# A change to a kernel

A Trainium2 kernel in raw Bass. Each change is traced through the code before it is run; then its result is given, and at the end why.

## The inputs

From the reference program:

~~~python
kernel_name = 'mk_xattn_ffn_d2_seqx_r8_daf3b9'
~~~

The reference program's inputs, by name, type and shape:

~~~text
x: float32 [16, 64, 512]
ctx_4096: float32 [16, 64, 512]
L0_xattn_Wq: float32 [512, 4096]
L0_xattn_Wk: float32 [512, 1024]
L0_xattn_Wv: float32 [512, 1024]
L0_xattn_Wo: float32 [4096, 512]
L0_xattn_q_norm_w: float32 [128]
L0_xattn_k_norm_w: float32 [128]
L0_ffn_gate_qweight: int32 [64, 1376]
L0_ffn_gate_scales: float32 [4, 1376]
L0_ffn_gate_qzeros: int32 [4, 172]
L0_ffn_gate_g_idx: int32 [512]
L0_ffn_up_qweight: int32 [64, 1376]
L0_ffn_up_scales: float32 [4, 1376]
L0_ffn_up_qzeros: int32 [4, 172]
L0_ffn_up_g_idx: int32 [512]
L0_ffn_down_qweight: int32 [172, 512]
L0_ffn_down_scales: float32 [10, 512]
L0_ffn_down_qzeros: int32 [10, 64]
L0_ffn_down_g_idx: int32 [1376]
L1_ffn_W_org: float32 [512, 512]
L1_ffn_lora_down: float32 [8, 512, 64]
L1_ffn_lora_up: float32 [8, 64, 512]
L1_ffn_lora_keys: float32 [8, 128]
L1_ffn_Wq: float32 [128, 512]
~~~

## The kernel

This version passes the check below. Parts that the changes do not touch are left out, as marked.

~~~python
from contextlib import ExitStack
import concourse.bass as bass
from concourse import mybir
F32 = mybir.dt.float32
F32R = mybir.dt.float32r
BF16 = mybir.dt.bfloat16
I32 = mybir.dt.int32
ALU = mybir.AluOpType
ACT = mybir.ActivationFunctionType
AX = mybir.AxisListType.X
P = 128
HI, LO = 0, 1
# ... lines 13 to 23 left out
def run_steps(step, total, after=None):
    for j in range(total):
        step(Step(0, j))
        if after is not None:
            after(j)
def block_kernel(nc, a, out, stop=None):
    x, ctx_in = a["x"], a["ctx_4096"]
    Wq, Wk, Wv, Wo = (a[f"L0_xattn_{n}"] for n in ("Wq", "Wk", "Wv", "Wo"))
    B, T, D = x.shape
    HD = a["L0_xattn_q_norm_w"].shape[0]
    KVH = Wk.shape[1] // HD
    G = Wq.shape[1] // HD // KVH
    KT = D // P
    PAIRS = B * T // P
    UNITS = KVH * PAIRS
    QW = G * HD
    QKV = QW + 2 * HD
    RMS_EPS, LN_EPS = 1e-6, 1e-5
    F = a["L0_ffn_gate_qweight"].shape[1]
    GG = a["L0_ffn_gate_scales"].shape[0]
# ... lines 44 to 49 stand in the diff
    assert (T, D, HD, G, PAIRS, KVH, QW, EXP * RANK) == (64, 512, 128, 4, 8, 8, 512, 512)
    x_t = x.rearrange("(q b) t d -> q (b t) d", b=2)
    ctx_t = ctx_in.rearrange("(q b) t d -> q (b t) d", b=2)
    out_t = out.rearrange("(q b) t d -> q (b t) d", b=2)
    root = ExitStack()
    with root:
        def sb(name, shape, dt, scope=root):
            return scope.enter_context(nc.sbuf_tensor(name, shape, dt))
        def sem(name):
            return root.enter_context(nc.semaphore(name))
        def sems(name, n):
            return [sem(f"{name}{k}") for k in range(n)]
        bank = [root.enter_context(nc.psum_tensor(f"bank{k}", [P, 512], F32)) for k in range(8)]
        acc = sb("acc", [P, PAIRS, D], F32)
        ident = sb("ident", [P, P], F32)
# ... lines 65 to 80 left out
        s0b = ExitStack()
# ... lines 82 to 90 left out
        aoT = sb("aoT", [P, 2, G, 2, T], F32R, s0b)
        ssq = sb("ssq", [P, 6], F32, s0b)
        msq = sb("msq", [P, 6], F32, s0b)
        rms = sb("rms", [P, 6], F32, s0b)
        nmax = sb("nmax", [P, 4], F32, s0b)
        psum_row = sb("psum_row", [P, 4], F32, s0b)
        rsum = sb("rsum", [P, 4], F32, s0b)
# ... lines 98 to 140 stand in the diff
            with ExitStack() as place:
# ... lines 142 to 147 stand in the diff
        qS = at(112096, "qS", [P, 2, 2, D], F32R)
        vS = at(120288, "vS", [P, 2, KT, 4, T], F32R)
        xn3 = at(128480, "xn3", [P, D], F32)
        qhl = at(132128, "qhl", [P, 2, D], F32R)
        pr = at(136224, "pr", [P, 2 * KT, D], F32)
        pmT = at(152608, "pmT", [P, 3, 2, D], F32R)
# ... lines 154 to 164 left out
        up = at(67040, "up", [P, 2, KT, D], F32R)
# ... lines 166 to 189 left out
        s_wqkv_hi, s_wqkv = sem("s_wqkv_hi"), sem("s_wqkv")
        s_wo_hi, s_wo = sem("s_wo_hi"), sem("s_wo")
        s_tc, s_tx = sem("s_tc"), sem("s_tx")
        s_chi, s_clo, s_xhi, s_xlo = sem("s_chi"), sem("s_clo"), sem("s_xhi"), sem("s_xlo")
        s_q, s_kv, s_t, s_s, s_pt, s_pv, s_o = (sem(f"s_{n}") for n in ("q", "kv", "t", "s", "pt", "pv", "o"))
        s_qsq, s_ksq, s_qT, s_kT, s_vhi, s_exp, s_phi, s_aohi = (
            sem(f"s_{n}") for n in ("qsq", "ksq", "qT", "kT", "vhi", "exp", "phi", "aohi"))
        s_qms, s_kms, s_qn, s_kn, s_vlo, s_max, s_plo, s_pn, s_aolo, s_acc = (
# ... lines 198 to 202 left out
        STEPS0 = UNITS + 4
# ... lines 204 to 206 left out
        def sp_first(sp):
            sp.dma_start(wqk[:, 0:1], a["L0_xattn_q_norm_w"].rearrange("(d o) -> d o", o=1)).then_inc(s_nw, 16)
            sp.dma_start(wqk[:, 1:2], a["L0_xattn_k_norm_w"].rearrange("(d o) -> d o", o=1)).then_inc(s_nw, 16)
            def qkv_piece(g, kt, freed):
                wait(sp, s_wqkv, freed)
                rows, slot = slice(kt * P, (kt + 1) * P), kt % 2
                sp.dma_start(wqkv_raw[:, slot, 0:QW], Wq[rows, g * QW:(g + 1) * QW]).then_inc(s_wqkv_in[slot], 16)
                sp.dma_start(wqkv_raw[:, slot, QW:QW + HD], Wk[rows, g * HD:(g + 1) * HD]).then_inc(s_wqkv_in[slot], 16)
                sp.dma_start(wqkv_raw[:, slot, QW + HD:QKV], Wv[rows, g * HD:(g + 1) * HD]).then_inc(s_wqkv_in[slot], 16)
# ... lines 216 to 228 stand in the diff
                if p == 3:
                    qkv_piece(0, 0, 0)
                if p == 5:
                    qkv_piece(0, 1, 0)
            wo_piece(0, 0, 0)
            wo_piece(0, 1, 0)
# ... lines 235 to 244 stand in the diff
            if p < PAIRS:
                b = bank[CTX_BANK[p]]
# ... lines 247 to 263 left out
        def pe_first(pe):
            pe.wait_ge(s_const, 4)
            first = Step(0, 0)
            for p in range(PAIRS + 1):
# ... lines 268 to 272 left out
                if p == 8:
                    pe.wait_ge(s_clo, 4)
# ... lines 275 to 281 stand in the diff
            return st.j == 0
        def query_projection(pe, st):
            p, par, _ = unit(st, 0)
            if p == 0:
                pe.wait_ge(s_wqkv, group_count(st, 0))
            wait(pe, s_qn, st.done(1))
# ... lines 288 to 291 left out
            mm.then_inc(s_q, 1)
        def key_projection(pe, st):
            p, par, _ = unit(st, 0)
# ... lines 295 to 303 left out
        def pe_step0(st):
# ... lines 305 to 319 left out
            if st.has(1, UNITS):
                pe.wait_ge(s_qT, st.done(1))
                pe.wait_ge(s_kT, st.done(1))
                wait(pe, s_exp, st.done(2, 4))
                for b in range(2):
                    for hp in range(2):
                        n = b * 2 + hp
# ... lines 327 to 332 stand in the diff
                for n in range(4):
                    mm = pe.transpose(b_pt[:, n * P:(n + 1) * P], prob[:, n, :], ident[:, :])
                mm.then_inc(s_pt, 1)
            if st.has(3, UNITS):
                p, par, _ = unit(st, 3)
                if p == 0:
                    pe.wait_ge(s_wo, group_count(st, 3))
                pe.wait_ge(s_aolo, st.done(3))
                wait(pe, s_acc, st.done(4))
                for h in range(G):
                    for n, (l, r) in enumerate(PASSES):
# ... lines 344 to 349 stand in the diff
                pe.wait_ge(s_vlo, st.done(2))
                wait(pe, s_aolo, st.done(3))
                for b in range(2):
                    for n, (l, r) in enumerate(PASSES):
# ... lines 354 to 458 left out
        def dve_step0(st):
            dve = nc.vector
            if st.has(3, UNITS):
                dve.wait_ge(s_aohi, st.done(3))
                dve.tensor_tensor(aoT[:, LO, :, :, :], b_pv[:, :].rearrange("p (b h t) -> p h b t", b=2, h=G),
                                  aoT[:, HI, :, :, :].bitcast(F32), ALU.subtract).then_inc(s_aolo, 1)
            if st.has(4, UNITS):
                p, _, _ = unit(st, 4)
                dve.wait_ge(s_o, st.done(4))
                dve.tensor_tensor(acc[:, p, :], b_o[:, :], acc[:, p, :], ALU.add).then_inc(s_acc, 1)
            if st.has(1, UNITS):
                _, _, par = unit(st, 1)
# ... lines 471 to 482 stand in the diff
                                  rms[:, 0:4].unsqueeze(2).to_broadcast([P, G, HD]), ALU.mult).then_inc(s_qn, 1)
                dve.wait_ge(s_ksq, st.done(0))
                wait(dve, s_rk, st.done(1))
                dve.tensor_reduce(ssq[:, 4:6], ksq[:, :, :], AX, ALU.add).then_inc(s_red, 1)
                dve.wait_ge(s_red, st.done(0, 2))
                dve.tensor_scalar(msq[:, 4:6], ssq[:, 4:6], 1.0 / HD, RMS_EPS, ALU.mult, ALU.add).then_inc(s_kms, 1)
# ... lines 489 to 538 left out
        def pool_first(pool):
            for p in range(PAIRS + 1):
# ... lines 541 to 545 left out
                elif n >= 0:
                    pool.wait_ge(s_wqkv_hi, n + 1)
                    pool.tensor_tensor(wqkv[:, 0, LO, n, :], wqkv_raw[:, n % 2, :], wqkv[:, 0, HI, n, :].bitcast(F32),
# ... lines 549 to 558 stand in the diff
            if st.has(0, UNITS):
                pool.wait_ge(s_qms, st.done(0))
                wait(pool, s_qn, st.done(1))
                pool.tensor_tensor(rms[:, 0:4], msq[:, 0:4], half_neg[:, 0:4], ALU.pow).then_inc(s_rq, 1)
# ... lines 563 to 568 stand in the diff
            n = which * PAIRS + p
            dve.bn_stats(stat[:, n % 16, :], acc[:, p, :]).then_inc(s_bn, 1)
            dve.wait_ge(s_bn, 2 * n + 1)
            dve.bn_aggr(mv[:, which, p, :], stat[:, n % 16, :]).then_inc(s_bn, 1)
            dve.wait_ge(s_bn, 2 * n + 2)
            dve.tensor_scalar(mv[:, which, p, 1:2], mv[:, which, p, 1:2], LN_EPS, None, ALU.add).then_inc(s_stat, 1)
        def ln_power(pool, which, p):
            pool.wait_ge(s_stat, which * PAIRS + p + 1)
            pool.tensor_tensor(rstd[:, which, p:p + 1], mv[:, which, p, 1:2], half_neg[:, 0:1], ALU.pow).then_inc(s_rstd, 1)
        def ln_apply(dve, which, p, to):
# ... lines 579 to 754 stand in the diff
            for t in ts:
                if f == 0 and half == 1:
                    pe.wait_ge(s_y2, t + 1)
                for k, (l, r) in enumerate(PASSES):
                    mm = pe.matmul(f_d[t][:, :], hT[0:w, l, t * P:(t + 1) * P], wd[0:w, f, r, :],
# ... lines 760 to 787 stand in the diff
            pe.wait_ge(s_xn, X2 * PAIRS + p + 1)
            if p == HP:
                pe.wait_ge(s_u, FT)
# ... lines 791 to 797 stand in the diff
        def tiles(b):
# ... lines 799 to 836 stand in the diff
                w = width(f)
# ... lines 838 to 843 stand in the diff
                        act.wait_ge(s_hval, n)
# ... lines 845 to 860 stand in the diff
            act.wait_ge(s_hval, n)
            act.activation(gact[0:w, :], f_g[0:w, :], ACT.Tanh, scale=0.5).then_inc(s_th, 1)
        def hidden_hi(act, n):
            w = width(n % FT)
            act.wait_ge(s_hval, n + 1)
# ... lines 866 to 970 stand in the diff
                    if n >= 1:
                        dve.wait_ge(s_hlo, n)
                    dve.tensor_tensor(hval[0:w, :], gact[0:w, :], f_u[0:w, :], ALU.mult).then_inc(s_hval, 1)
# ... lines 974 to 984 stand in the diff
                if n == FT + 1:
                    dve_values(dve, 0)
        def gate_times(dve, f):
            n, w = FT + f, width(f)
            dve.wait_ge(s_th, f + 1)
            dve.scalar_tensor_tensor(out=gact[0:w, :], in0=gact[0:w, :], scalar=1.0, in1=f_g[0:w, :],
                                     op0=ALU.add, op1=ALU.mult).then_inc(s_gact, 1)
# ... lines 992 to 1002 left out
        def x2_lo(dve, p):
            dve.tensor_tensor(x2_tile(LO, p), tiles(f_z[p % 2]), x2_tile(HI, p).bitcast(F32), ALU.subtract).then_inc(s_x2lo, 1)
# ... lines 1005 to 1021 left out
            sem(f"s_{n}") for n in ("s1", "m1", "e1", "r1", "n1", "t1", "p1", "p1l", "v1", "ve"))
# ... lines 1023 to 1028 left out
        CW = 256
# ... lines 1030 to 1087 left out
        def sp_l1x(sp):
# ... lines 1089 to 1093 left out
            def stack(n):
                q, b = divmod(n, 2)
                rows = slice(b * T, (b + 1) * T)
# ... lines 1097 to 1100 left out
                for part in (HI, LO):
                    to = slice(part * T, (part + 1) * T)
# ... lines 1103 to 1109 stand in the diff
                stack(2 * q)
                if 1 <= q < PAIRS - 1:
# ... lines 1112 to 1723 left out
        def pool_slot(pool, k):
            if 1 <= k <= TILES:
                t = k - 1
                pool.wait_ge(s_r1, t + 1)
                of, to = pr_of(t // KT)
# ... lines 1729 to 1761 left out
        s_out = sem("s_out")
        @block.sync
        def _(sp):
# ... lines 1765 to 1769 left out
        def _(pool):
# ... lines 1771 to 1776 stand in the diff
            pool_first(pool)
# ... lines 1778 to 1781 left out
        def _(pe):
# ... lines 1783 to 1787 left out
        def _(act):
# ... lines 1789 to 1793 left out
        def _(dve):
# ... lines 1795 to 1812 left out
~~~

## The check

Each version is built for the chip and then run in the instruction-level simulator with its race detector on. The run must end, and the outputs must be finite and agree with the reference within bounds. A version can fail by a data race, a semaphore race, a deadlock, NaN or inf, wrong values, a read of memory that it has not written, or a refusal by the build. The simulator fills memory that was never written with NaN and refuses most reads of bytes that still belong to an earlier tile.

## Change 1, to the kernel above

~~~diff
--- before.py
+++ after.py
@@ -44,6 +44,7 @@
     GD = a["L0_ffn_down_scales"].shape[0]
     FT = -(-F // P)
     HALF = B * T // 2
+    HP = PAIRS // 2
     EXP = a["L1_ffn_lora_down"].shape[0]
     RANK = a["L1_ffn_lora_down"].shape[2]
     KD = a["L1_ffn_Wq"].shape[0]
@@ -98,43 +99,12 @@
         s0c = ExitStack()
         xn0 = sb("xn0", [P, 2, D], F32, s0c)
         s0c.close()
-        s_raw = sb("s_raw", [P, 2 * F + D], F32, s0b)
         s0b.close()
         s0.close()
-        GATE, UP, DOWN = 0, F, 2 * F
-        ZS = 2 * F + D
         s1 = ExitStack()
         wd = sb("wd", [P, FT, 2, D], F32R, s1)
         x2T = sb("x2T", [P, 2, KT, HALF], F32R, s1)
         hT = sb("hT", [P, 2, HALF], F32R, s1)
-        zs = sb("zs", [P, 2, ZS], BF16, s1)
-        oh_gu = sb("oh_gu", [P, 2, D], BF16, s1)
-        oh_d = sb("oh_d", [P, F], BF16, s1)
-        pid = sb("pid", [P, 1], I32, s1)
-        shift = sb("shift", [P, 1], I32, s1)
-        grp_i = sb("grp_i", [P, 1], I32, s1)
-        grp = sb("grp", [P, 1], F32, s1)
-        s1a = ExitStack()
-        z_raw = sb("z_raw", [32, ZS // 8], I32, s1a)
-        z_int = sb("z_int", [32, ZS // 8, 8], I32, s1a)
-        s1a.close()
-        s1c = ExitStack()
-        below_wo = 2 * KT * PAIRS * 4 * T + 2 * QKV + 2 * D + 2 * 2 * KT * QKV
-        so_far = FT * 2 * D + 2 * KT * HALF + 2 * HALF + ZS + D + F // 2 + 4
-        sb("gap", [P, below_wo - so_far], F32, s1c)
-        idx_raw = sb("idx_raw", [P, 2 * D + F], I32, s1c)
-        idx_n = sb("idx_n", [P, F], F32, s1c)
-        s1c.close()
-        s1b = ExitStack()
-        packed = sb("packed", [P, 3, 512], I32, s1b)
-        nib = sb("nib", [P, 256], I32, s1b)
-        wint = sb("wint", [P, 256], F32, s1b)
-        wtmp = sb("wtmp", [P, 2, 256], F32, s1b)
-        xn2 = sb("xn2", [P, 2, D], F32, s1b)
-        wgu = sb("wgu", [P, FT, 2, 2, KT, P], F32R, s1b)
-        gact = sb("gact", [P, HALF], F32, s1b)
-        hval = sb("hval", [P, HALF], F32, s1b)
-        s1b.close()
         s1.close()
         S1_END = 34272
         def at(offset, name, shape, dt):
@@ -142,6 +112,19 @@
                 if offset > S1_END:
                     sb(f"to_{name}", [P, (offset - S1_END) // 4], F32, place)
                 return sb(name, shape, dt, place)
+        rows = at(215712, "rows", [P, 2, 2 * D], F32)
+        qch = at(223904, "qch", [P, 2, D], I32)
+        z_raw = at(228000, "z_raw", [P, 3, 8], I32)
+        idx_raw = at(228128, "idx_raw", [P, 2 * KT + FT], I32)
+        idx_n = at(228224, "idx_n", [P, 2 * KT + FT], F32)
+        idx = at(228320, "idx", [P, 2 * KT + FT], I32)
+        pid = at(228416, "pid", [P, 1], I32)
+        shift = at(228448, "shift", [P, 1], I32)
+        wload = at(103904, "wload", [P, 3, 3, D], F32)
+        xn2 = at(123936, "xn2", [P, HP, D], F32)
+        wgu = at(132128, "wgu", [P, FT, 2, 2, KT, P], F32R)
+        gact = at(222240, "gact", [P, HALF], F32)
+        hval = at(224288, "hval", [P, HALF], F32)
         cx = at(99808, "cx", [P, 2, D], F32)
         chl = at(103904, "chl", [P, 2, D], F32R)
         kS = at(108000, "kS", [P, 2, D], F32R)
@@ -216,13 +199,16 @@
             def wo_piece(g, h, freed):
                 wait(sp, s_wo, freed)
                 sp.dma_start(wo_raw[:, h % 2, :], Wo[g * QW + h * HD:g * QW + (h + 1) * HD, :]).then_inc(s_wo_in[h % 2], 16)
-            def group(g):
-                for n in range(4):
-                    qkv_piece(g, n, 4 * g + n - 1)
-                    if n == 0:
-                        wo_piece(g - 1, 3, 4 * g - 2)
-                    else:
-                        wo_piece(g, n - 1, 4 * g + n - 2)
+            def weight_load(j):
+                g, t = divmod(j, PAIRS)
+                if t % 2 == 0:
+                    n = 4 * (g + 1) + t // 2 + 2
+                    if n < 4 * KVH:
+                        qkv_piece(n // 4, n % 4, n - 1)
+                else:
+                    n = 4 * g + 3 + t // 2 + 2
+                    if n < 4 * KVH:
+                        wo_piece(n // 4, n % 4, n - 1)
             for p in range(PAIRS):
                 sp.dma_start(acc[:, p, :], x_t[p]).then_inc(sx[p], 16)
                 sp.dma_start(ctx_raw[:, p, :], ctx_t[p]).then_inc(sc[p], 16)
@@ -235,10 +221,14 @@
             qkv_piece(0, 2, 1)
             qkv_piece(0, 3, 2)
             wo_piece(0, 2, 1)
-            for g in range(1, KVH):
-                group(g)
-            sp_scales(sp)
-            wo_piece(KVH - 1, 3, 4 * KVH - 2)
+            qkv_piece(1, 0, 3)
+            wo_piece(0, 3, 2)
+            qkv_piece(1, 1, 4)
+            wo_piece(1, 0, 3)
+            sp_tables(sp)
+            for j in range(STEPS0 - 6):
+                sp_quantized(sp, j)
+                weight_load(j)
         CTX_BANK = (0, 1, 0, 1, 5, 6, 5, 6)
         X_BANK = (2, 3, 2, 3, 7, 4, 7, 5)
         def pe_tokens(pe, p):
@@ -275,7 +265,7 @@
                     key_projection(pe, first)
             pe.wait_ge(s_clo, PAIRS)
             pe.wait_ge(s_xlo, PAIRS)
-            run_steps(pe_step0, STEPS0, pe_ahead)
+            run_steps(pe_step0, STEPS0)
         def group_count(st, lag):
             return 4 * ((st.j - lag) // PAIRS + 1)
         def is_first(st):
@@ -327,6 +317,13 @@
                         mm = pe.matmul(b_s[:, n * P:(n + 1) * P], qT[:, b, 2 * hp:2 * hp + 2, :], kT[:, b, :],
                                        start=True, stop=True)
                 mm.then_inc(s_s, 1)
+            if st.j == UNITS:
+                pe.wait_ge(s_qT, UNITS)
+                pe.wait_ge(s_kT, UNITS)
+                x2_transposes(pe, 0)
+                x2_transposes(pe, 1)
+            if st.j == UNITS + 2:
+                inner_product(pe, 0, 0)
             if st.has(2, UNITS):
                 pe.wait_ge(s_pn, st.done(2))
                 wait(pe, s_plo, st.done(3))
@@ -344,6 +341,9 @@
                         mm = pe.matmul(b_o[:, :], aoT[:, l, h, :, :], wo[:, par, r, h, :],
                                        start=(h == 0 and n == 0), stop=(h == G - 1 and n == 2))
                 mm.then_inc(s_o, 1)
+            if st.j == UNITS + 1:
+                x2_transposes(pe, 2)
+                x2_transposes(pe, 3)
             if st.has(2, UNITS):
                 _, _, par = unit(st, 2)
                 pe.wait_ge(s_plo, st.done(2))
@@ -471,12 +471,14 @@
                 dve.wait_ge(s_vhi, st.done(1))
                 dve.tensor_tensor(vv[:, par, LO, :, :], b_kv[:, :].rearrange("p (b c) -> p b c", b=2)[:, :, HD:2 * HD],
                                   vv[:, par, HI, :, :].bitcast(F32), ALU.subtract).then_inc(s_vlo, 1)
+            dve_between(dve, st.j, "q")
             if st.has(0, UNITS):
                 dve.wait_ge(s_qsq, st.done(0))
                 wait(dve, s_rq, st.done(1))
                 dve.tensor_reduce(ssq[:, 0:4], qsq[:, :, :], AX, ALU.add).then_inc(s_red, 1)
                 dve.wait_ge(s_red, st.done(0, 2) - 1)
                 dve.tensor_scalar(msq[:, 0:4], ssq[:, 0:4], 1.0 / HD, RMS_EPS, ALU.mult, ALU.add).then_inc(s_qms, 1)
+                dve_between(dve, st.j, "rq")
                 dve.wait_ge(s_rq, st.done(0))
                 wait(dve, s_t, st.done(1))
                 dve.tensor_tensor(qn[:, :, :], b_q[:, :].rearrange("p (h d) -> p h d", h=G),
@@ -549,10 +551,6 @@
                                        ALU.subtract).then_inc(s_wqkv, 1)
             run_steps(pool_step0, STEPS0, pool_after0)
         def pool_after0(j):
-            pool = nc.gpsimd
-            if j == 2:
-                pool.wait_ge(s_tx, PAIRS)
-                pool.memset(s_raw[:, :], 0.0).then_inc(s_zero, 1)
             pool_ahead(j)
         def pool_step0(st):
             pool = nc.gpsimd
@@ -563,6 +561,7 @@
                 pool.wait_ge(s_kms, st.done(0))
                 wait(pool, s_kn, st.done(1))
                 pool.tensor_tensor(rms[:, 4:6], msq[:, 4:6], half_neg[:, 4:6], ALU.pow).then_inc(s_rk, 1)
+            gather_row(pool, st.j)
             lo_piece(pool, st)
         s_bn = sem("s_bn")
         def ln_stats(dve, which, p):
@@ -579,176 +578,185 @@
             dve.wait_ge(s_rstd, which * PAIRS + p + 1)
             dve.tensor_scalar(to, acc[:, p, :], mv[:, which, p, 0:1], rstd[:, which, p:p + 1],
                               ALU.subtract, ALU.mult).then_inc(s_xn, 1)
-        s_pid, s_col, s_zero = sem("s_pid"), sem("s_col"), sem("s_zero")
-        s_idx, s_sraw, s_zraw = sem("s_idx"), sem("s_sraw"), sem("s_zraw")
-        s_idx_v, s_scale_v, s_zero_v = sem("s_idx_v"), sem("s_scale_v"), sem("s_zero_v")
-        s_packed = sems("s_packed", 3)
-        s_nib, s_zs, s_wt, s_whi, s_wlo = sem("s_nib"), sem("s_zs"), sem("s_wt"), sem("s_whi"), sem("s_wlo")
+        s_pid, s_shift, s_blank = sem("s_pid"), sem("s_shift"), sem("s_blank")
+        s_zraw, s_idx, s_zi, s_idx_n = sem("s_zraw"), sem("s_idx"), sem("s_zi"), sem("s_idx_n")
+        s_line, s_tab = sem("s_line"), sem("s_tab")
+        s_row, s_q_in, s_w_out = sems("s_row", 2), sems("s_q_in", 2), sems("s_w_out", 2)
+        s_deq = sem("s_deq")
+        s_w_in = sems("s_w_in", 3)
+        s_whi, s_wlo = sem("s_whi"), sem("s_wlo")
         s_tx2, s_x2hi, s_x2lo = sem("s_tx2"), sem("s_x2hi"), sem("s_x2lo")
         s_g, s_u, s_d, s_gact, s_hval, s_hhi, s_hlo, s_y2 = (
             sem(f"s_{n}") for n in ("g", "u", "d", "gact", "hval", "hhi", "hlo", "y2"))
         f_g, f_u = bank[0], bank[1]
         f_z = bank[2:4]
         f_d = bank[4:8]
-        SCALE_ROWS = (0, 64, 96)
-        TABLES = (("gate", GATE, F, GG), ("up", UP, F, GG), ("down", DOWN, D, GD))
-        CHUNKS = 6
-        HP = PAIRS // 2
+        FIRST = 5
+        WEIGHTS = (("gate", F, GG), ("up", F, GG), ("down", D, GD))
+        BLOCKS = -(-F // D)
+        CHUNKS = 2 * KT * BLOCKS + FT
+        z_line = [nc.dram_tensor(f"z_line_{m}", (g, n), F32).ap() for m, n, g in WEIGHTS]
+        w_gu = nc.dram_tensor("w_gu", (FT, P, 2, KT, P), F32).ap()
+        w_d = nc.dram_tensor("w_d", (F, D), F32).ap()
+        table = {(k, b): nc.dram_tensor(f"table_{m}_{b}", (g, 2 * min(D, n - b * D)), F32).ap()
+                 for k, (m, n, g) in enumerate(WEIGHTS) for b in range(-(-n // D))}
         ALONE = 3
         EVEN_DONE = UNITS - PAIRS
-        s_rest = sem("s_rest")
-        HALF_ZS, QUARTER_ZS = ZS // 2, ZS // 4
         X2 = 1
         def width(f):
             return min(P, F - f * P)
-        def sp_scales(sp):
-            sp.wait_ge(s_zero, 1)
-            for m, at, n, g in TABLES:
-                for row in SCALE_ROWS:
-                    sp.dma_start(s_raw[row:row + g, at:at + n], a[f"L0_ffn_{m}_scales"]).then_inc(s_sraw, 16)
+        def chunk(c):
+            if c < 2 * KT * BLOCKS:
+                i, b = divmod(c, BLOCKS)
+                return i // KT, i % KT, b, min(D, F - b * D), P, i
+            f = c - 2 * KT * BLOCKS
+            return 2, f, 0, D, width(f), 2 * KT + f
+        def stores(c):
+            return 1 + (c < 2 * KT * BLOCKS and c % BLOCKS == BLOCKS - 1)
+        def stored(c):
+            return 16 * sum(stores(b) for b in range(c % 2, c + 1, 2))
+        def sp_tables(sp):
+            sp.wait_ge(s_blank, 2)
+            for k, (m, n, g) in enumerate(WEIGHTS):
+                sp.dma_start(z_raw[0:g * n // 64, k, :], a[f"L0_ffn_{m}_qzeros"].rearrange("g c -> (g c)")
+                             .rearrange("(p c) -> p c", c=8)).then_inc(s_zraw, 16)
+                for b in range(-(-n // D)):
+                    w = min(D, n - b * D)
+                    sp.dma_start(table[k, b][:, w:2 * w], a[f"L0_ffn_{m}_scales"][:, b * D:b * D + w]).then_inc(s_tab, 16)
+            for k, m in enumerate(("gate", "up")):
+                sp.dma_start(idx_raw[:, k * KT:(k + 1) * KT],
+                             a[f"L0_ffn_{m}_g_idx"].rearrange("(t p) -> p t", p=P),
+                             allow_slow_non_contiguous=True).then_inc(s_idx, 16)
+            rest = F // P * P
+            sp.dma_start(idx_raw[:, 2 * KT:2 * KT + F // P],
+                         a["L0_ffn_down_g_idx"][0:rest].rearrange("(t p) -> p t", p=P),
+                         allow_slow_non_contiguous=True).then_inc(s_idx, 16)
+            sp.dma_start(idx_raw[0:F - rest, 2 * KT + F // P:2 * KT + FT],
+                         a["L0_ffn_down_g_idx"][rest:F].rearrange("(p o) -> p o", o=1)).then_inc(s_idx, 16)
+        def quantized_load(sp, c):
+            k, t, b, w, rows_, _ = chunk(c)
+            if c >= 2:
+                sp.wait_ge(s_w_out[c % 2], stored(c - 2))
+            if c == 0:
+                sp.wait_ge(s_line, 48)
+            if c == 1:
+                sp.wait_ge(s_zi, 9)
+            name = WEIGHTS[k][0]
+            sp.dma_start(qch[0:rows_, c % 2, 0:w],
+                         a[f"L0_ffn_{name}_qweight"][(t * P) // 8:(t * P + rows_) // 8, b * D:b * D + w]
+                         .unsqueeze(1).to_broadcast([rows_ // 8, 8, w])).then_inc(s_q_in[c % 2], 16)
+        def weight_store(sp, c):
+            k, t, b, w, rows_, _ = chunk(c)
+            sp.wait_ge(s_deq, 3 * c + 3)
+            src = qch[0:rows_, c % 2, 0:w].bitcast(F32)
+            if k == 2:
+                sp.dma_start(w_d[t * P:t * P + rows_, :], src).then_inc(s_w_out[c % 2], 16)
+                return
+            f, whole = b * KT, w // P
+            sp.dma_start(w_gu[f:f + whole, :, k, t, :].rearrange("f p n -> p f n"),
+                         src[:, 0:whole * P].rearrange("p (f n) -> p f n", n=P)).then_inc(s_w_out[c % 2], 16)
+            if w > whole * P:
+                sp.dma_start(w_gu[f + whole, :, k, t, 0:w - whole * P], src[:, whole * P:w]).then_inc(s_w_out[c % 2], 16)
+        def sp_quantized(sp, j):
+            if j == 2:
+                sp.wait_ge(s_zi, 9)
+                for k, (m, n, g) in enumerate(WEIGHTS):
+                    sp.dma_start(z_line[k].rearrange("g c -> (g c)").rearrange("(p c) -> p c", c=64),
+                                 qch[0:g * n // 64, 0, k * 64:(k + 1) * 64].bitcast(F32)).then_inc(s_line, 16)
+            if j == 3:
+                sp.wait_ge(s_line, 48)
+                for k, (m, n, g) in enumerate(WEIGHTS):
+                    for b in range(-(-n // D)):
+                        w = min(D, n - b * D)
+                        sp.dma_start(table[k, b][:, 0:w], z_line[k][:, b * D:b * D + w]).then_inc(s_tab, 16)
+                quantized_load(sp, 0)
+                quantized_load(sp, 1)
+            for c in range(CHUNKS):
+                if j == done_step(c) + 1 and c + 2 < CHUNKS:
+                    quantized_load(sp, c + 2)
+            for c in range(CHUNKS):
+                if j == done_step(c):
+                    weight_store(sp, c)
+        def done_step(c):
+            return FIRST + (3 * c + 2) // 2
+        def weight_tile(sp, f):
+            w = width(f)
+            if f >= 3:
+                sp.wait_ge(s_wlo, 3 * (f - 2))
+            for k in range(2):
+                sp.dma_start(wload[:, f % 3, k, :].rearrange("p (t n) -> p t n", t=KT)[:, :, 0:w],
+                             w_gu[f, :, k, :, 0:w]).then_inc(s_w_in[f % 3], 16)
+            sp.dma_start(wload[0:w, f % 3, 2, :], w_d[f * P:f * P + w, :]).then_inc(s_w_in[f % 3], 16)
         def sp_ffn(sp):
+            for c in (CHUNKS - 2, CHUNKS - 1):
+                sp.wait_ge(s_w_out[c % 2], stored(c))
+            sp.wait_ge(s_wo, 4 * KVH)
             sp.wait_ge(s_q, EVEN_DONE)
             sp.wait_ge(s_kv, EVEN_DONE)
-            for m, at, n, g in TABLES:
-                sp.dma_start(z_raw[0:g, at // 8:(at + n) // 8], a[f"L0_ffn_{m}_qzeros"]).then_inc(s_zraw, 16)
-            sp.wait_ge(s_o, EVEN_DONE)
-            for n, (m, count) in enumerate((("gate", D), ("up", D), ("down", F))):
-                sp.dma_start(idx_raw[:, n * D:n * D + count],
-                             a[f"L0_ffn_{m}_g_idx"].rearrange("(o k) -> o k", o=1).to_broadcast([P, count])).then_inc(s_idx, 16)
-            sp.wait_ge(s_zero_v, 18)
             for f in range(FT):
-                w = width(f)
-                for k, m in enumerate(("gate", "up")):
-                    if f >= 1:
-                        sp.wait_ge(s_nib, 2 * (CHUNKS * (f - 1) + 2 * k + 2) - 1)
-                    rows = a[f"L0_ffn_{m}_qweight"].rearrange("(t r) n -> t r n", t=KT)
-                    for kt in range(KT):
-                        sp.dma_start(packed[:, k, kt * P:kt * P + w],
-                                     rows[kt, :, f * P:f * P + w].unsqueeze(1).to_broadcast([P // 8, 8, w])
-                                     ).then_inc(s_packed[k], 16)
-                if f >= 1:
-                    sp.wait_ge(s_nib, 2 * CHUNKS * f - 1)
-                sp.dma_start(packed[0:w, 2, :],
-                             a["L0_ffn_down_qweight"][f * P // 8:(f * P + w) // 8, :].unsqueeze(1)
-                             .to_broadcast([w // 8, 8, D])).then_inc(s_packed[2], 16)
+                weight_tile(sp, f)
+        def gather_row(pool, j):
+            for c in range(CHUNKS):
+                if j != (FIRST - 1 if c < 2 else done_step(c - 2)):
+                    continue
+                k, _, b, w, rows_, col = chunk(c)
+                if c == 0:
+                    pool.wait_ge(s_tab, 16 * 14)
+                    pool.wait_ge(s_idx_n, 6)
+                    pool.wait_ge(s_tx, PAIRS)
+                if c >= 2:
+                    pool.wait_ge(s_deq, 3 * (c - 2) + 3)
+                pool.indirect_dma_start(rows[0:rows_, c % 2, 0:2 * w], None, table[k, b][:, :],
+                                        bass.IndirectOffsetOnAxis(idx[0:rows_, col:col + 1], 0)).then_inc(s_row[c % 2], 16)
         def pool_ahead(j):
             pool = nc.gpsimd
             n = j - EVEN_DONE
-            if n == 1:
-                pool.wait_ge(s_kv, EVEN_DONE)
-                pool.wait_ge(s_wo, 4 * KVH)
-                pool.iota(pid[:, :], pattern=[[0, 1]], base=0, channel_multiplier=1).then_inc(s_pid, 1)
-                pool.memset(zs[:, 0, :], 0.0).then_inc(s_zero, 1)
-            if 2 <= n <= 5:
-                half = n % 2
-                pool.wait_ge(s_scale_v, n - 1)
-                for q in (2 * half, 2 * half + 1):
-                    cols = slice(q * QUARTER_ZS, (q + 1) * QUARTER_ZS)
-                    pool.tensor_tensor(s_raw[:, cols], s_raw[:, cols], zs[:, 1, cols],
-                                       ALU.subtract).then_inc(s_rest, 1)
             if 5 <= n <= 8:
                 ln_power(pool, X2, n - 5)
-            if 9 <= n <= 11:
-                w_lo(pool, 0, (2 * (n - 9), 2 * (n - 9) + 1))
-        def w_lo(pool, f, ks):
+            if n == 8:
+                w_lo(pool, 0, (0, 1, 2))
+        def w_lo(eng, f, ks):
             for k in ks:
-                c = CHUNKS * f + k
-                dst, rows = weight_chunk(f, k, LO)
-                hi, _ = weight_chunk(f, k, HI)
-                pool.wait_ge(s_whi, c + 1)
-                pool.tensor_tensor(dst, chunk_shape(wtmp[:, c % 2, :], f, k), hi.bitcast(F32),
-                                   ALU.subtract).then_inc(s_wlo, 1)
+                eng.wait_ge(s_whi, 3 * f + k + 1)
+                eng.tensor_tensor(weight_part(f, k, LO), weight_raw(f, k), weight_part(f, k, HI).bitcast(F32),
+                                  ALU.subtract).then_inc(s_wlo, 1)
+        def weight_part(f, k, part):
+            w = width(f)
+            if k < 2:
+                return wgu[:, f, part, k, :, 0:w]
+            return wd[0:w, f, part, :]
+        def weight_raw(f, k):
+            w = width(f)
+            if k < 2:
+                return wload[:, f % 3, k, :].rearrange("p (t n) -> p t n", t=KT)[:, :, 0:w]
+            return wload[0:w, f % 3, 2, :]
         def pool_ffn(pool):
             for p in range(HP, PAIRS):
                 ln_power(pool, X2, p)
-            for f in range(1, FT):
-                w_lo(pool, f, range(CHUNKS))
-        def weight_chunk(f, k, part):
-            w = width(f)
-            if k < 4:
-                return wgu[:, f, part, k // 2, 2 * (k % 2):2 * (k % 2) + 2, 0:w], P
-            return wd[0:w, f, part, (k - 4) * 256:(k - 3) * 256], w
-        def chunk_shape(ap, f, k):
-            w = width(f)
-            if k < 4:
-                return ap.rearrange("p (t n) -> p t n", t=2)[:, :, 0:w]
-            return ap[0:w, :]
-        def zs_bank(f, k):
-            c = CHUNKS * f + k
-            return bank[c] if c < 2 else f_z[c % 2]
-        def zero_scale(f, k, which):
-            b, w = zs_bank(f, k), width(f)
-            if k < 4:
-                return b[:, :].rearrange("p (t z n) -> p t z n", t=2, z=2)[:, :, which, 0:w]
-            return b[0:w, which * 256:(which + 1) * 256]
-        def pe_ahead(j):
-            pe = nc.tensor
-            n = j - UNITS
-            if n == 0:
-                pe.wait_ge(s_qT, UNITS)
-                pe.wait_ge(s_kT, UNITS)
-                x2_transposes(pe, 0)
-                x2_transposes(pe, 1)
-                pe.wait_ge(s_idx_v, 8)
-                pe.wait_ge(s_scale_v, 6)
-                pe.wait_ge(s_zero_v, 18)
-                pe.wait_ge(s_qn, UNITS)
-                pe.wait_ge(s_vlo, UNITS)
-                spread(pe, 0, (0, 1))
-            if n == 1:
-                x2_transposes(pe, 2)
-                x2_transposes(pe, 3)
-            if n == 2:
-                spread(pe, 0, (2, 3))
-                inner_product(pe, 0, 0)
-            if n == 3:
-                spread(pe, 0, (4, 5))
-        def spread(pe, f, ks):
-            w = width(f)
-            for k in ks:
-                c = CHUNKS * f + k
-                b = zs_bank(f, k)
-                if c >= 4:
-                    pe.wait_ge(s_wt, c - 1)
-                elif c >= 2:
-                    pe.wait_ge(s_x2lo, HP)
-                if k < 4:
-                    at = (GATE, UP)[k // 2] + f * P
-                    for t in range(2):
-                        kt = 2 * (k % 2) + t
-                        mm = pe.matmul(b[:, t * 256:(t + 1) * 256].rearrange("p (z n) -> p z n", z=2)[:, :, 0:w],
-                                       oh_gu[:, k // 2, kt * P:(kt + 1) * P], zs[:, :, at:at + w],
-                                       start=True, stop=True)
-                else:
-                    at = DOWN + (k - 4) * 256
-                    mm = pe.matmul(b[0:w, :].rearrange("p (z n) -> p z n", z=2), oh_d[:, f * P:f * P + w],
-                                   zs[:, :, at:at + 256], start=True, stop=True)
-                mm.then_inc(s_zs, 1)
-        def spread_next(pe, n, k):
-            if n + 1 < FT:
-                spread(pe, n + 1, (k,))
         def inner_product(pe, n, m):
             half, f = divmod(n, FT)
             w = width(f)
             b, used, done = ((f_g, s_gact, s_g), (f_u, s_hval, s_u))[m]
             if half == 0:
-                pe.wait_ge(s_wlo, CHUNKS * f + 2 * m + 2)
+                pe.wait_ge(s_wlo, 3 * f + m + 1)
             if n >= 1:
                 pe.wait_ge(used, n)
+            elif m == 0:
+                pe.wait_ge(s_x2lo, HP)
+                pe.wait_ge(s_qn, UNITS)
+            else:
+                pe.wait_ge(s_kn, UNITS)
+                pe.wait_ge(s_vlo, UNITS)
             for kt in range(KT):
                 for k, (l, r) in enumerate(PASSES):
                     mm = pe.matmul(b[0:w, :], wgu[:, f, l, m, kt, 0:w], x2T[:, r, kt, :],
                                    start=(kt == 0 and k == 0), stop=(kt == KT - 1 and k == 2))
-                if kt == KT // 2 - 1 and n >= 1:
-                    spread_next(pe, n, 2 * m)
             mm.then_inc(done, 1)
-            if n >= 1:
-                spread_next(pe, n, 2 * m + 1)
         def down(pe, n, ts):
             half, f = divmod(n, FT)
             w = width(f)
             if half == 0:
-                pe.wait_ge(s_wlo, CHUNKS * (f + 1))
+                pe.wait_ge(s_wlo, 3 * (f + 1))
             if n == 0:
                 pe.wait_ge(s_acc, UNITS)
             pe.wait_ge(s_hlo, n + 1)
@@ -760,28 +768,20 @@
                                    start=(f == 0 and k == 0), stop=(f == FT - 1 and k == 2))
             return mm
         def pe_ffn(pe):
-            def whole_down(n, now):
-                down(pe, n, (0, 1))
-                spread_next(pe, now, 4)
-                down(pe, n, (2, 3)).then_inc(s_d, 1)
-                spread_next(pe, now, 5)
+            def whole_down(n):
+                down(pe, n, range(HP)).then_inc(s_d, 1)
             for n in range(FT + ALONE):
                 half, f = divmod(n, FT)
                 if half == 1 and f == 0:
-                    pe.wait_ge(s_wt, CHUNKS * FT)
                     for p in range(HP, PAIRS):
                         x2_transposes(pe, p)
-                    whole_down(n - 1, n)
+                    whole_down(n - 1)
                     pe.wait_ge(s_x2lo, PAIRS)
                 if n >= 1:
                     inner_product(pe, n, 0)
-                else:
-                    spread(pe, 1, (0, 1))
                 inner_product(pe, n, 1)
                 if f >= 1:
-                    whole_down(n - 1, n)
-                elif n == 0:
-                    spread(pe, 1, (2, 3, 4, 5))
+                    whole_down(n - 1)
                 if n == FT + 1:
                     pe_context(pe, 0)
         def x2_transposes(pe, p):
@@ -791,7 +791,7 @@
             if p >= 2:
                 pe.wait_ge(s_x2lo, p - 1)
             for kt in range(KT):
-                mm = pe.transpose(f_z[p % 2][:, kt * P:(kt + 1) * P], xn2[:, p % 2, kt * P:(kt + 1) * P], ident[:, :])
+                mm = pe.transpose(f_z[p % 2][:, kt * P:(kt + 1) * P], xn2[:, p % HP, kt * P:(kt + 1) * P], ident[:, :])
             mm.then_inc(s_tx2, 1)
         def x2_tile(part, p):
             return x2T[:, part, :, p % HP * P:(p % HP + 1) * P]
@@ -799,38 +799,28 @@
             return b[:, :].rearrange("p (k t) -> p k t", k=KT)
         def act_ahead(j):
             act = nc.scalar
-            n = j - EVEN_DONE
-            if 1 <= n <= 6:
-                part, half = divmod(n - 1, 2)
-                row = SCALE_ROWS[part]
-                cols = slice(half * HALF_ZS, (half + 1) * HALF_ZS)
-                if n == 1:
-                    act.wait_ge(s_sraw, 16 * 9)
-                    act.wait_ge(s_wo, 4 * KVH)
-                    act.wait_ge(s_kv, EVEN_DONE)
-                if part >= 1:
-                    act.wait_ge(s_rest, 2 * (n - 2))
-                act.activation(zs[row:P, 1, cols], s_raw[row:P, cols], ACT.Copy).then_inc(s_scale_v, 1)
-            if n == 8:
+            n = j - UNITS
+            if n == -1:
+                w_hi(act, 0, (0, 1))
+            if n == 0:
                 x2_hi(act, 0)
                 x2_hi(act, 1)
-            if n == 9:
+                w_hi(act, 0, (2,))
+            if n == 1:
                 x2_hi(act, 2)
                 x2_hi(act, 3)
-                w_hi(act, 0, (0, 1))
-            if n == 10:
-                w_hi(act, 0, (2, 3))
-            if n == 11:
-                w_hi(act, 0, (4, 5))
         def x2_hi(act, p):
             act.wait_ge(s_tx2, p + 1)
             act.activation(x2_tile(HI, p), tiles(f_z[p % 2]), ACT.Copy).then_inc(s_x2hi, 1)
         def w_hi(act, f, ks):
             for k in ks:
-                c = CHUNKS * f + k
-                dst, _ = weight_chunk(f, k, HI)
-                act.wait_ge(s_wt, c + 1)
-                act.activation(dst, chunk_shape(wtmp[:, c % 2, :], f, k), ACT.Copy).then_inc(s_whi, 1)
+                act.wait_ge(s_w_in[f % 3], 48 * (f // 3 + 1))
+                if f == 0:
+                    act.wait_ge(s_q, UNITS)
+                    act.wait_ge(s_kv, UNITS)
+                if f == 2:
+                    act.wait_ge(s_acc, UNITS)
+                act.activation(weight_part(f, k, HI), weight_raw(f, k), ACT.Copy).then_inc(s_whi, 1)
         def act_ffn(act):
             for n in range(FT + ALONE):
                 half, f = divmod(n, FT)
@@ -838,6 +828,8 @@
                 if n == FT:
                     for p in range(HP, PAIRS):
                         x2_hi(act, p)
+                if n + 1 < FT:
+                    w_hi(act, f + 1, (0, 1, 2))
                 if half == 0:
                     act.wait_ge(s_g, n + 1)
                     if n >= 1:
@@ -845,16 +837,12 @@
                     act.activation(gact[0:w, :], f_g[0:w, :], ACT.Silu).then_inc(s_gact, 1)
                 else:
                     gate_tanh(act, f)
-                if n + 1 < FT:
-                    w_hi(act, f + 1, (0, 1, 2, 3))
                 if n == FT:
                     act_context(act, 0)
                 if n == FT + 1:
                     act_queries(act, 0)
                     act_values(act, 0)
                 hidden_hi(act, n)
-                if n + 1 < FT:
-                    w_hi(act, f + 1, (4, 5))
         def gate_tanh(act, f):
             n, w = FT + f, width(f)
             act.wait_ge(s_g, n + 1)
@@ -866,105 +854,80 @@
             if n >= 1:
                 act.wait_ge(s_d, n)
             act.activation(hT[0:w, HI, :], hval[0:w, :], ACT.Copy).then_inc(s_hhi, 1)
-        def one_hot(dve, part):
-            cols, g, to = ((slice(0, 2 * D), GG, oh_gu[:, :, :].rearrange("p m k -> p (m k)")),
-                           (slice(2 * D, 2 * D + F), GD, oh_d[:, :]))[part // 2]
-            raw, n = idx_raw[:, cols], idx_n[:, 0:cols.stop - cols.start]
-            if part:
-                dve.wait_ge(s_idx_v, 2 * part)
-            if part % 2 == 0:
-                dve.tensor_scalar(n, raw, 0.0, float(g), ALU.is_lt, ALU.mult).then_inc(s_idx_v, 1)
-                dve.wait_ge(s_idx_v, 2 * part + 1)
-                dve.tensor_tensor(n, raw, n, ALU.add).then_inc(s_idx_v, 1)
+        def dve_between(dve, j, where):
+            if j in (1, 2) and where == "end":
+                if j == 1:
+                    dve.wait_ge(s_zraw, 48)
+                at_ = qch[0:96, 1, 0:192].rearrange("p (k c j) -> p k c j", k=3, c=8)
+                for k in range(4 * (j - 1), 4 * j):
+                    dve.tensor_scalar(at_[:, :, :, k], z_raw[0:96, :, :], 4 * k, 15,
+                                      ALU.logical_shift_right, ALU.bitwise_and).then_inc(s_zi, 1)
+                if j == 2:
+                    dve.wait_ge(s_zi, 8)
+                    dve.tensor_scalar(qch[0:96, 0, 0:192].bitcast(F32), qch[0:96, 1, 0:192], 1, None, ALU.add).then_inc(s_zi, 1)
+            if j == 3 and where == "end":
+                dve.wait_ge(s_pid, 1)
+                dve.tensor_scalar(shift[:, :], pid[:, :], 7, 2, ALU.bitwise_and, ALU.logical_shift_left).then_inc(s_shift, 1)
+                dve.wait_ge(s_idx, 64)
+                parts = ((slice(0, 2 * KT), GG), (slice(2 * KT, 2 * KT + FT), GD))
+                for cols, g in parts:
+                    dve.tensor_scalar(idx_n[:, cols], idx_raw[:, cols], 0.0, float(g), ALU.is_lt, ALU.mult).then_inc(s_idx_n, 1)
+                for k, (cols, g) in enumerate(parts):
+                    dve.wait_ge(s_idx_n, k + 1)
+                    dve.tensor_tensor(idx_n[:, cols], idx_raw[:, cols], idx_n[:, cols], ALU.add).then_inc(s_idx_n, 1)
+                for k, (cols, g) in enumerate(parts):
+                    dve.wait_ge(s_idx_n, k + 3)
+                    dve.tensor_scalar(idx[:, cols], idx_n[:, cols], float(g - 1), 0.0, ALU.min, ALU.max).then_inc(s_idx_n, 1)
+            if where in ("q", "rq"):
+                o = 2 * (j - FIRST) + (where == "rq")
+                if 0 <= o < 3 * CHUNKS:
+                    dequant(dve, *divmod(o, 3))
+        def dequant(dve, c, step):
+            _, _, _, w, rows_, _ = chunk(c)
+            q = qch[0:rows_, c % 2, 0:w]
+            if step == 0:
+                if c == 0:
+                    dve.wait_ge(s_shift, 1)
+                dve.wait_ge(s_q_in[c % 2], 16 * (c // 2 + 1))
+                dve.tensor_scalar(q, q, shift[0:rows_, 0:1], 15, ALU.logical_shift_right, ALU.bitwise_and).then_inc(s_deq, 1)
+            elif step == 1:
+                dve.wait_ge(s_row[c % 2], 16 * (c // 2 + 1))
+                dve.wait_ge(s_deq, 3 * c + 1)
+                dve.tensor_tensor(q.bitcast(F32), q, rows[0:rows_, c % 2, 0:w], ALU.subtract).then_inc(s_deq, 1)
             else:
-                dve.tensor_scalar(n, n, float(g - 1), 0.0, ALU.min, ALU.max).then_inc(s_idx_v, 1)
-                dve.wait_ge(s_idx_v, 2 * part + 1)
-                dve.tensor_scalar(to, n, grp[:, 0:1], None, ALU.is_equal).then_inc(s_idx_v, 1)
-        ZERO_TABLES = ((GG, GATE, UP + F), (GD, DOWN, DOWN + D))
+                dve.wait_ge(s_deq, 3 * c + 2)
+                dve.tensor_tensor(q.bitcast(F32), q.bitcast(F32), rows[0:rows_, c % 2, w:2 * w], ALU.mult).then_inc(s_deq, 1)
         def dve_ahead(j):
             dve = nc.vector
             n = j - EVEN_DONE
-            if n == 1 or n == 2:
-                if n == 1:
-                    dve.wait_ge(s_zraw, 48)
-                for k in range(4 * (n - 1), 4 * n):
-                    for g, lo, hi in ZERO_TABLES:
-                        dve.tensor_scalar(z_int[0:g, lo // 8:hi // 8, k], z_raw[0:g, lo // 8:hi // 8], 4 * k, 15,
-                                          ALU.logical_shift_right, ALU.bitwise_and).then_inc(s_zero_v, 1)
-            if n == 2:
-                dve.wait_ge(s_pid, 1)
-                dve.tensor_scalar(shift[:, :], pid[:, :], 7, 2, ALU.bitwise_and, ALU.logical_shift_left).then_inc(s_col, 1)
-                dve.tensor_scalar(grp_i[:, :], pid[:, :], 31, None, ALU.bitwise_and).then_inc(s_col, 1)
-                dve.wait_ge(s_col, 2)
-                dve.tensor_copy(grp[:, :], grp_i[:, :]).then_inc(s_col, 1)
-            if n == 3:
-                dve.wait_ge(s_zero_v, 16)
-                dve.wait_ge(s_zero, 2)
-                for g, lo, hi in ZERO_TABLES:
-                    dve.tensor_scalar(zs[0:g, 0, lo:hi], z_int[0:g, lo // 8:hi // 8, :].rearrange("p c j -> p (c j)"), 1, None,
-                                      ALU.add).then_inc(s_zero_v, 1)
-            if n == 4:
-                dve.wait_ge(s_col, 3)
-                dve.wait_ge(s_idx, 48)
-            if 4 <= n <= 7:
-                one_hot(dve, n - 4)
-            if n == 6 or n == 7:
-                dve.wait_ge(s_zero_v, 18)
-                ln_apply(dve, X2, n - 6, xn2[:, n - 6, :])
-            if n == 9:
-                for p in (2, 3):
-                    dve.wait_ge(s_tx2, p - 1)
-                    ln_apply(dve, X2, p, xn2[:, p % 2, :])
-            if n == 9 or n == 10:
-                for p in (2 * (n - 9), 2 * (n - 9) + 1):
-                    dve.wait_ge(s_x2hi, p + 1)
-                    x2_lo(dve, p)
-            if n == 9 or n == 10:
-                dequant(dve, 0, (2 * (n - 9), 2 * (n - 9) + 1))
-            if n == 11:
-                dequant(dve, 0, (4, 5))
+            dve_between(dve, j, "end")
+            if 6 <= n <= 8:
+                for p in ((0,), (1,), (2, 3))[n - 6]:
+                    if n == 6:
+                        dve.wait_ge(s_q, EVEN_DONE)
+                        dve.wait_ge(s_kv, EVEN_DONE)
+                    ln_apply(dve, X2, p, xn2[:, p % HP, :])
             if n >= 4:
                 dve.wait_ge(s_acc, EVEN_DONE + n - 3)
                 ln_stats(dve, X2, n - 4)
-        def dequant(dve, f, ks):
-            w = width(f)
-            for k in ks:
-                c = CHUNKS * f + k
-                kind = k // 2
-                if k % 2 == 0:
-                    dve.wait_ge(s_packed[kind], (64, 64, 16)[kind] * (f + 1))
-                if c >= 1:
-                    dve.wait_ge(s_nib, 2 * c)
-                raw = chunk_shape(packed[:, kind, (k % 2) * 256:(k % 2 + 1) * 256], f, k)
-                n_, i_, t_ = (chunk_shape(v, f, k) for v in (nib[:, :], wint[:, :], wtmp[:, c % 2, :]))
-                rows = P if k < 4 else w
-                dve.tensor_scalar(n_, raw, shift[0:rows, 0:1], 15, ALU.logical_shift_right,
-                                  ALU.bitwise_and).then_inc(s_nib, 1)
-                dve.wait_ge(s_nib, 2 * c + 1)
-                dve.wait_ge(s_zs, c + 1)
-                if c >= 1:
-                    dve.wait_ge(s_wt, c)
-                dve.tensor_tensor(i_, n_, zero_scale(f, k, 0), ALU.subtract).then_inc(s_nib, 1)
-                dve.wait_ge(s_nib, 2 * c + 2)
-                if c >= 2:
-                    dve.wait_ge(s_wlo, c - 1)
-                dve.tensor_tensor(t_, i_, zero_scale(f, k, 1), ALU.mult).then_inc(s_wt, 1)
+            if n == 8 or n == 9:
+                for p in (2 * (n - 8), 2 * (n - 8) + 1):
+                    dve.wait_ge(s_x2hi, p + 1)
+                    x2_lo(dve, p)
         def dve_ffn(dve):
             for n in range(FT + ALONE):
                 half, f = divmod(n, FT)
                 w = width(f)
                 if n == FT - 1:
-                    for p in (HP, HP + 1):
-                        ln_apply(dve, X2, p, xn2[:, p % 2, :])
+                    for p in range(HP, PAIRS):
+                        ln_apply(dve, X2, p, xn2[:, p % HP, :])
                 if n == FT:
                     for p in range(HP, PAIRS):
                         dve.wait_ge(s_x2hi, p + 1)
                         x2_lo(dve, p)
-                        if p + 2 < PAIRS:
-                            ln_apply(dve, X2, p + 2, xn2[:, p % 2, :])
                     add_down(dve, 0)
                 if n + 1 < FT:
-                    dequant(dve, f + 1, (0, 1, 2))
+                    w_lo(dve, f + 1, (0, 1, 2))
                 if half == 0:
                     dve.wait_ge(s_gact, n + 1)
                     dve.wait_ge(s_u, n + 1)
@@ -974,11 +937,7 @@
                 else:
                     gate_times(dve, f)
                     hidden_times(dve, f, f_u)
-                if n + 1 < FT:
-                    dequant(dve, f + 1, (3, 4))
                 hidden_lo(dve, n)
-                if n + 1 < FT:
-                    dequant(dve, f + 1, (5,))
                 if n == FT:
                     dve_stats(dve, 0)
                     dve_queries(dve, 0)
@@ -1103,7 +1062,7 @@
                     sp.dma_start(kS[to, b, :].bitcast(F32), chl[rows, part, :].bitcast(F32)).then_inc(s_kq[b], 16)
                     sp.dma_start(qS[to, b, :, :].bitcast(F32), qhl[rows, :, :].bitcast(F32)).then_inc(s_kq[b], 16)
             down_t = a["L1_ffn_lora_down"].rearrange("e (t p) r -> t p e r", p=P)
-            sp.wait_ge(s_zs, CHUNKS * FT)
+            sp.wait_ge(s_wqkv, 4 * KVH)
             context(0)
             context(1)
             for q in range(PAIRS):
@@ -1771,6 +1730,9 @@
             pool.memset(ident[:, :], 0.0).then_inc(s_const, 1)
             pool.memset(half_neg[:, :], -0.5).then_inc(s_const, 1)
             pool.memset(inv_sqrt_t[:, :], float(T) ** -0.5).then_inc(s_const, 1)
+            pool.memset(z_raw[:, :, :], 0).then_inc(s_blank, 1)
+            pool.memset(idx_raw[:, :], 0).then_inc(s_blank, 1)
+            pool.iota(pid[:, :], pattern=[[0, 1]], base=0, channel_multiplier=1).then_inc(s_pid, 1)
             pool.wait_ge(s_const, 3)
             pool.affine_select(out=ident[:, :], in_=ident[:, :], compare_op=ALU.not_equal, fill=1.0, base=0,
                                pattern=[[-1, P]], channel_multiplier=1).then_inc(s_const, 1)
~~~

### Trace

1. The diff, in order:
 - HP is defined early. The old s_raw, zs, packed and one-hot buffers go. Fixed-offset buffers arrive: rows, qch, z_raw, idx*, pid, shift, wload, xn2, wgu, gact, hval.
 - SP: weight_load(j), sp_tables and sp_quantized replace group().
 - PE: x2 transposes and inner_product(0, 0) move inside steps 64 to 66 (banks 2, 3, 0).
 - DVE: dve_between does the zero points, indices and dequantization during attention.
 - Pool: memset(s_raw) goes, gather_row arrives, and w_lo(0) runs at n == 8.
 - DRAM scratch: z_line, table, w_gu, w_d. Semaphores s_row, s_q_in, s_w_out, s_deq, s_w_in are added.
 - ACT: w_hi reads wload. FFN: `w_lo(dve, f + 1, ...)` replaces dequant, so s_wlo has a Pool caller and a DVE caller.
 - sp_l1x waits on s_wqkv instead of s_zs. The Pool block gains memsets and an iota ahead of pool_first.

2. Offsets. wgu spans 222240-132128 = 90112 = 11*8192 bytes, so FT = 11, BLOCKS = 3 and CHUNKS = 24+11 = 35. rows is 215712..223904, qch ..228000, z_raw ..228096, and shift starts at 228448 and pads to 228480. That is below 229376. Old s_raw was 4*(2F+512) bytes, at least 12 KiB in the same part of memory. Nothing printed shows space running out.

3. Are the tables complete before the gather? Scales give 3+3+1 = 7 DMAs and zeros 7 more; the wait is `s_tab, 16 * 14`. z_raw and idx_raw are memset before `s_blank` 2. s_zi gets 4+4+1 = 9. idx_n gets 2+2+2 = 6 increments, and each dependent pair waits. z_line is read after `s_line` 48. Every byte has a writer, and the index is clamped to 0..g-1.

4. Chunk rotation. Chunk 0 dequantizes at j = 5, 5, 6; done_step(0) = 6. SP loads chunk 2 at j = 7 after `s_w_out[0]` 16. Chunk 2 starts at o = 6, j = 8. Its gather is at Pool step 6 after s_deq 3. In the middle, chunk 17 has b = 2, two stores, and stored(17) counts the extra ones of its parity. The last, chunk 34, finishes at j = 5+104//2 = 57, inside range(62). s_row and s_q_in rise 16 per use and wait 16*(c//2+1). DVE's "rq" work comes before its s_rq wait, and Pool issues s_rq and s_rk before gather_row blocks on s_deq, so no cycle appears there. Pacing of lo_piece is in left-out lines.

5. Reused SBUF. wload (103904..122336) and xn2 (..132128) are guarded by s_wo 32 and by s_q and s_kv 56. w_hi for f = 0 waits s_q and s_kv 64 before wgu and wd; f = 2 waits s_acc 64. rows and qch lie under wgu f = 10, gact and hval; SP passes both s_w_out totals before any weight_tile, so those writes come after. wload slot f%3 is refilled after s_wlo 3*(f-2), which is exact if that count is contributed in order. Whether it is depends on the producers, taken up in step 7.

6. PE moves. At j = 64 banks 2 and 3 wait s_qT and s_kT 64. DVE's xn2 tiles 0..3 come at j = 62..64, from rstd at Pool n = 5..8. x2_lo(2, 3) runs at DVE j = 65, before PE step 66 waits s_x2lo 4. Bank 0 waits s_qn, bank 1 waits s_kn and s_vlo. This chain closes without a deadlock.

7. Who increments s_wlo? Pool: `if n == 8: w_lo(pool, 0, (0, 1, 2))`, values intended 1, 2, 3. DVE: in dve_ffn at n = 0, `w_lo(dve, f + 1, (0, 1, 2))`, values intended 4, 5, 6. The eng.wait_ge in w_lo is `s_whi, 3 * f + k + 1`; DVE's first waits s_whi 4. Neither waits on s_wlo. Is DVE's increment ordered after Pool's three by another path?

8. Following s_whi 4: ACT does w_hi(0) for k = 0, 1 at j = 63 and k = 2 at j = 64, then w_hi(1) at act_ffn n = 0, before its s_g wait. It needs s_w_in[1] 48, and SP issues weight_tile(1) with no s_wlo wait since f < 3. So s_whi 4 does not need Pool to have subtracted anything of tile 0.

9. Following DVE's own history: its step 67 waits s_o 64, and PE issues that matmul in step 66 after inner_product(0, 0), which waits `s_wlo` 1. That orders Pool's k = 0 only. pool_step0 after unit 63 has no has(0) work, and pool_ffn's ln_power for p >= 4 is consumed by DVE only at n = FT-1 = 10. Nothing carries Pool's k = 1 or k = 2 to DVE before w_lo(1, 0).

10. The consumer: PE at n = 0 runs inner_product(0, 1) with `pe.wait_ge(s_wlo, 3 * f + m + 1)`, value 2. With Pool at count 1, DVE's tile-1 subtraction can supply the second increment. PE would then read wgu[:, 0, LO, 1] while Pool has yet to write it. down(0) waits 3 and SP's weight_tile(3) waits 3, with the same ambiguity. The Trainium skill's overview says engines run in parallel and meet only through semaphores, so Pool's likely earlier finish gives no order. In the old code all s_wlo increments came from Pool's one queue.

11. Remaining places. cx at 99808 waits s_wqkv 32, which covers the raw weight consumption. Later xn2 reuse follows s_x2hi and s_x2lo. The new Pool operations touch SBUF or DRAM, never PSUM. Layer 1 details left out cannot be judged.

12. Weighing: the slots, counts and regions above close. The split of s_wlo between Pool and DVE does not: the wait for 2 can be met by unordered increments from two engines. The data race on wgu is its consequence, so the semaphore race is expected to be reported first.

Verdict before the run: it fails with a semaphore race (chance of passing: 9 in 100).

### Result

The version failed with a semaphore race.

~~~text
SemaphoreRace: DVE (I-14717) increments semaphore 186:s_wlo from 3 to 4 and is not ordered after SP (I-448)'s wait for it >= 3, which can be met by Pool (I-1329) (incremented it to 2), Pool (I-1331) (incremented it to 3) and also by Pool (I-1329) (incremented it to 2) and this update: on hardware the wait may pass after either.
~~~

## Trying a fix

Steps 7 to 10 found this fault. DVE's `s_wlo` increment to 4 opens tile 1; Pool's to 2 and 3 close tile 0; SP's wait for 3 precedes `weight_tile(3)`. DVE must wait for Pool's third increment first; one line before its `w_lo` covers every `s_wlo` wait.

~~~diff
--- before.py
+++ after.py
@@ -928,4 +928,5 @@
                     add_down(dve, 0)
                 if n + 1 < FT:
+                    dve.wait_ge(s_wlo, 3 * (f + 1))
                     w_lo(dve, f + 1, (0, 1, 2))
                 if half == 0:
~~~

At n = 0 DVE waits for 3, so its increment to 4 follows the three from Pool that the waits of PE and SP count. Later waits ask only for DVE's own earlier increments. Pool's `w_lo` of tile 0 needs `s_whi` 3 from ACT at step 64, before `dve_ffn`, so no cycle is seen. The rest of the FFN and layer 1 had not been shown clean by the failed run, and a hidden fault there is the main risk. Chance of passing: 80 in 100.

The patched version passed the check.

The pass confirms that the count's order is now settled in the simulator; the patched version was not run on a chip. The argument against a cycle rested in part on left-out lines, such as `lo_piece`; the run ended, so no deadlock arose there. The patch cures the fault. It gives up one overlap: DVE can no longer begin tile 1's subtractions while Pool still works on tile 0. From n = 1 on, the added wait asks for increments already queued ahead of it on DVE, so the decisive one is at n = 0.

## Why change 1 failed

The rule for a wait for at least a count: an increment it did not count is safe if ordered after the wait, or after the increments the wait counted. Before the change Pool's one queue gave that order. On a chip (not run), SP could refill `wload` slot 0 while Pool still reads `weight_raw(0, 2)`, and `down` of tile 0 could read `wd` LO unwritten.

The trace in hindsight. The verdict was right, and steps 7 and 8 decided it. Step 10 led with PE's wait for 2. The message names SP's wait for 3, which step 10 gave last; Pool's increment to 2 is present in both of its alternatives, so it leaves the PE case open. Step 12's consequence, a race on `wgu`, follows from that open case; the named pair endangers `wload` slot 0. Step 5's guard of `s_wo` 32 is direct for `wload`, in `sp_ffn`. For `xn2` it holds by a chain: DVE at j = 62 has waited for `s_o` 59, and PE waits for `s_wo` 32 before the matmuls of unit 56. Step 9's "Nothing carries" rested partly on the left-out `lo_piece`; the message confirms it for k = 2 only.

To carry over. When a change moves part of a job to a second engine and both raise the same semaphore, check for each wait on it that every increment the wait does not count is ordered after the wait, or after the increments that it counts.
